# A change to a kernel

A Trainium2 kernel in raw Bass. Each change is traced through the code before it is run; then its result is given, and at the end why.

## The inputs

The reference program's inputs, by name, type and shape:

~~~text
x: float32 [4, 512, 512]
fside_BxS2xS2_0: float32 [4, 512, 512]
ctx_1024: float32 [4, 512, 256]
L0_attn_w_qa: float32 [512, 384]
L0_attn_q_norm_w: float32 [384]
L0_attn_w_qb: float32 [384, 3072]
L0_attn_w_kva: float32 [512, 192]
L0_attn_kv_norm_w: float32 [128]
L0_attn_w_kvb: float32 [128, 4096]
L0_attn_w_o: float32 [2048, 512]
L0_ffn_router_w: float32 [8, 512]
L0_ffn_w1: float32 [8, 512, 128]
L0_ffn_w2: float32 [8, 128, 512]
L0_ffn_w3: float32 [8, 512, 128]
~~~

## The kernel

This version passes the check below. Parts that the changes do not touch are left out, as marked.

~~~python
import concourse.bass as bass
from concourse import mybir
from contextlib import ExitStack
import math
B, L, D = 4, 512, 512
P = 128
TB = L // P
NT = B * TB
DC = D // P
H, DN, DR, DV = 16, 128, 64, 128
QL, KVL = 384, 128
QC = QL // P
# ... lines 13 to 20 left out
def decoder_layer(nc, x, fside, ctxw, w_qa, q_norm_w, w_qb, w_kva, kv_norm_w, w_kvb, w_o,
# ... lines 22 to 30 left out
    x1_dram = nc.dram_tensor("x_after_attention", (B, L, D), fp32, kind="Internal").ap()
    with es:
# ... lines 33 to 37 left out
        banks = [es.enter_context(nc.psum_tensor(f"bank{i}", [P, 512], fp32)) for i in range(8)]
# ... lines 39 to 61 left out
        WA = take(2 * DC * AW, fp16)
        WQ = take(2 * QC * H * DN, fp16)
        WR = take(2 * QC * H * DR, fp16)
# ... lines 65 to 116 left out
        SA = take(DC * AW)
# ... lines 118 to 152 left out
        bankb = [b_[:, :].bitcast(bf16) for b_ in banks]
# ... lines 154 to 170 left out
        def kr(par, kind, tok, n):
            return at(arena16, place_of(par) + (CT_N + CN_N + kind * L + tok), n)
# ... lines 173 to 182 left out
        def qr(par, kind, tok, n):
            return QR[:, (par * 3 + kind) * L + tok:(par * 3 + kind) * L + tok + n]
# ... lines 185 to 196 left out
        def walk(pair):
            for i in range(NPAIR):
                n = i // 2 + TB
                pair(i, i & 1, first=(i == 0), last=(i == NPAIR - 1),
                     prep=(n, (n >> 2) & 1, n & 3) if n < NT else None,
                     ahead=n + 1 if i & 1 and n + 1 < NT else None)
# ... lines 203 to 205 left out
        WF = [take(TB * D) for _ in range(2)]
# ... lines 207 to 212 left out
        WC = [take(TB * INNER) for _ in range(2)]
# ... lines 214 to 218 left out
        QXT = [take(DC * L, bf16) for _ in range(2)]
        QWT = [take(DC * L, bf16) for _ in range(2)]
        assert place[0] <= XA_AT
        place[0] = XA_AT + TB * D
        SG = [take(TB * INNER) for _ in range(2)]
        AG = [take(TB * INNER) for _ in range(2)]
        assert place[0] <= prepared
        place[0] = prepared
        moe = place[0]
        NX.append(take(TB * D))
        HF = [take(TB * D) for _ in range(2)]
        assert place[0] <= XN_AT
        place[0] = XN_AT
        XB += [take(TB * D), XA]
        assert place[0] <= CH_AT
        place[0] = CH_AT
        RWN = take(D)
        RT = take(DC * E)
        AMT = [t[:, 0:32] for t in sm]
        AM = [t[:, 32:40] for t in sm]
        SS, RS = [t[:, 40:44] for t in sm], [t[:, 44:48] for t in sm]
        XM, WM = [t[:, 48:52] for t in sm], [t[:, 52:56] for t in sm]
        IV = [(t[:, 56:60], t[:, 86:90]) for t in sm]
        q6, qmv, qcar = [sm[0][:, 60:84], take(24)], sm[1][:, 60:68], sm[1][:, 68:69]
        pcar = sm[0][:, 84:85]
        qeps, qrs = sm[1][:, 70:74], sm[1][:, 74:78]
        place[0] = moe
        MXT = take(D)
        XT32, XTB = take(D), take(D, bf16)
        MSG = [take(E * FF) for _ in range(2)]
# ... lines 249 to 255 stand in the diff
        (wf_in, wc_in, w1_in, w3_in, w2_in, rw_in, w_cast) = (
            sem(n) for n in ("wf_in", "wc_in", "w1_in", "w3_in", "w2_in", "rw_in", "w_cast"))
        x_in = [sem(f"x_in{b}") for b in range(B - 1)]
        late_const = sem("late_const")
        q_stat, q_agg, q_var, q_rstd, q_norm = (sem(n) for n in ("q_stat", "q_agg", "q_var", "q_rstd", "q_norm"))
        c_t, c_max, c_own, c_pow, c_inv, c_bc = (sem(n) for n in ("c_t", "c_max", "c_own", "c_pow", "c_inv", "c_bc"))
        x_q, x_t, x_te, w_q, w_t, w_te = (sem(n) for n in ("x_q", "x_t", "x_te", "w_q", "w_t", "w_te"))
        qx_r, qw_r, v_bc, l_mm, l_out = (sem(n) for n in ("qx_r", "qw_r", "v_bc", "l_mm", "l_out"))
        w_row, x_own, w_own = (sem(n) for n in ("w_row", "x_own", "w_own"))
        act_s, act_m, wsb_made, x2_made = sem("act_s"), sem("act_m"), sem("wsb_made"), sem("x2_made")
        rt_t, rt_made = sem("rt_t"), sem("rt_made")
        m_stat, m_agg, m_var, m_rstd, m_norm, m_t, m_t32, m_tb = (
            sem(n) for n in ("m_stat", "m_agg", "m_var", "m_rstd", "m_norm", "m_t", "m_t32", "m_tb"))
        m_sc, m_own, m_dz, m_ez, m_w = (sem(n) for n in ("m_sc", "m_own", "m_dz", "m_ez", "m_w"))
        m_x, m_silu, m_h, m_ht, m_hte, m_y, m_out, y_out = (
            sem(n) for n in ("m_x", "m_silu", "m_h", "m_ht", "m_hte", "m_y", "m_out", "y_out"))
        LIN = ((D, 0), (INNER, 1))
        def batch_of(r, u):
            return r * 2 + u
        def layer_of(r, l, u):
            return r * 4 + (l * 2 + u)
        HALVES = [(r, l, u) for r in range(B // 2) for l in range(2) for u in range(2)]
        def preceding(h):
            k = HALVES.index(h)
            return HALVES[k - 1] if k > 0 else None
        def succeeding(h):
            r, l, u = h
            return (r, 1, u) if l == 0 else ((r + 1, 0, u) if r + 1 < B // 2 else None)
        def out_bank(u, t):
            return banks[4 * u + (0, 1, 3, 2)[t]]
        def xall(n):
            return at(XB[n // TB], n % TB * D, D)
        def rounded_rows(l, u, kind):
            return QX[u] if kind == 0 else (WF[u] if l == 0 else WC[u]).bitcast(bf16)[:, 0:TB * D]
        def load_weights(sp, u, l, b, after=None):
            w, s, done = ((fside, WF, wf_in), (ctxw, WC, wc_in))[l]
            if after is not None:
                sp.wait_ge(w_t, after * TB + TB)
                sp.wait_ge(done, 32)
            sp.dma_start(s[u].rearrange("p (t n) -> p t n", t=TB),
                         w[b].rearrange("(t p) n -> p t n", p=P)).then_inc(done, 16)
        def load_rows(sp, b):
            sp.wait_ge(xa_out, 16 * (b + 1))
            sp.dma_start(XB[b].rearrange("p (t n) -> p t n", t=TB),
                         x1_dram[b].rearrange("(t p) n -> p t n", p=P)).then_inc(x_in[b], 16)
        def first_loads(sp):
            for k in range(4):
                sp.wait_ge(pt_in[k], 32 * NPAIR)
            sp.wait_ge(qn_mm, 2 * NPAIR)
            sp.wait_ge(r_mm, NPAIR)
            sp.wait_ge(cn_made, NT)
            load_rows(sp, 0)
            for u in range(2):
                load_weights(sp, u, 0, batch_of(0, u))
            load_rows(sp, 1)
            load_rows(sp, 2)
        def later_sync(sp):
            sp.wait_ge(y_mm, NPAIR)
            for u in range(2):
                load_weights(sp, u, 1, batch_of(0, u))
            for c in range(DC):
                sp.dma_start(W1S.rearrange("p (c e f) -> p c e f", c=DC, e=E)[:, c],
                             w1[:, c * P:(c + 1) * P, :].rearrange("e p f -> p e f")).then_inc(w1_in, 16)
            sp.dma_start(RWN[0:E, :], router_w).then_inc(rw_in, 16)
            for c in range(DC):
                sp.dma_start(W3S.rearrange("p (c e f) -> p c e f", c=DC, e=E)[:, c],
# ... lines 322 to 333 left out
            def store(n):
                sp.wait_ge(m_out, n + 1)
                sp.dma_start(out.rearrange("b l n -> (b l) n")[n * P:(n + 1) * P, :], xall(n)).then_inc(y_out, 16)
            for n in range(0, NT):
# ... lines 338 to 340 left out
            store(NT - 2)
            store(NT - 1)
            sp.wait_ge(y_out, 16 * NT)
        def later_pool(pool):
# ... lines 345 to 350 left out
                pool.tensor_tensor(qrs, qeps, half, ALU.pow).then_inc(q_rstd, 1)
                root(r, 0, u)
            def gate_product(r, u):
                for t in range(TB):
                    pool.wait_ge(act_s, (r * 2 + u) * TB + t + 1)
                    pool.tensor_tensor(AG[u][:, t * INNER:(t + 1) * INNER],
                                       SG[u][:, t * INNER:(t + 1) * INNER],
                                       HF[u][:, t * D + INNER:(t + 1) * D], ALU.mult).then_inc(act_m, 1)
            def residual(r, u):
                pool.wait_ge(l_out, layer_of(r, 1, u) * TB + TB)
                pool.tensor_tensor(pcar, half[:, 0:1], half[:, 0:1], ALU.mult)
                X = XB[batch_of(r, u)]
                pool.tensor_tensor(X, X, HF[u], ALU.add).then_inc(x2_made, 1)
            for u in range(2):
                first_root(0, u)
            for r, l, u in HALVES:
                if l == 0:
                    gate_product(r, u)
                    root(r, 1, u)
                else:
                    if r + 1 < B // 2:
                        first_root(r + 1, u)
                    if r + 1 < B // 2 or u == 0:
                        residual(r, u)
            pool.wait_ge(x2_made, B)
            for e in range(E):
                last = pool.memset(IOTA[:, e:e + 1], float(e))
# ... lines 378 to 384 stand in the diff
            rstd_of(0)
            second(0)
            rstd_of(1)
            rstd_of(2)
            second(1)
            for n in range(1, NT - 2):
                rstd_of(n + 2)
                second(n + 1)
            second(NT - 1)
        def later_act(act):
            act.preload_act_table_set("silu_and_others")
            def cast(dst, src, loaded):
                act.wait_ge(loaded, DC * 16)
                act.activation(dst, src, ACT.Copy).then_inc(w_cast, 1)
            def rows_of(l, u, kind):
                return (NX[u] if l == 0 else AG[u]) if kind == 0 else HF[u]
            def rounded(r, l, u, kind):
                wid, li = LIN[l][0], layer_of(r, l, u)
                made, own = ((x_q, x_own), (w_q, w_own))[kind]
                stride = wid if kind == 0 else D
                rows, iv = rows_of(l, u, kind), IV[u][kind]
                act.wait_ge(own, li * 4 + 4)
                for t in range(TB):
                    w = rows[:, t * stride:t * stride + wid]
                    act.activation(w, w, ACT.Copy, bias=ROUND, scale=iv[:, t:t + 1]).then_inc(made, 1)
            def whole(r, l, u, kind):
                wid, li = LIN[l][0], layer_of(r, l, u)
                made, done = ((x_q, qx_r), (w_q, qw_r))[kind]
                stride = wid if kind == 0 else D
                rows = rows_of(l, u, kind)
                for t in range(TB):
                    act.wait_ge(made, li * TB + t + 1)
                    act.activation(rounded_rows(l, u, kind)[:, t * D:t * D + wid], rows[:, t * stride:t * stride + wid],
                                   ACT.Copy, bias=-ROUND).then_inc(done, 1)
            def transposed(r, l, u, kind):
# ... lines 420 to 429 stand in the diff
                act.activation(WSB[u], banks[4 * u + 2][:, :], ACT.Copy).then_inc(wsb_made, 1)
            def silu(r, u):
                for t in range(TB):
                    act.wait_ge(l_out, layer_of(r, 0, u) * TB + t + 1)
                    act.activation(SG[u][:, t * INNER:(t + 1) * INNER], HF[u][:, t * D:t * D + INNER], ACT.Silu)\
                        .then_inc(act_s, 1)
            for h in HALVES:
                r, l, u = h
                prev = preceding(h)
                rounded(r, l, u, 0)
                whole(r, l, u, 0)
                rounded(r, l, u, 1)
                if prev is not None and prev[1] == 0:
                    silu(prev[0], prev[2])
                transposed(r, l, u, 0)
                whole(r, l, u, 1)
                output_scales(r, l, u)
                transposed(r, l, u, 1)
                if h == (0, 1, 0):
                    cast(W1B, W1S, w1_in)
                if h == (0, 1, 1):
# ... lines 451 to 456 stand in the diff
                act.activation(XT32, banks[0][:, :], ACT.Copy).then_inc(m_t32, 1)
            def silus(n):
                act.wait_ge(m_x, 2 * n + 1)
                if n >= 2:
                    act.wait_ge(m_h, n - 1)
# ... lines 462 to 473 stand in the diff
                k = [0]
                def link(ins):
                    k[0] += 1
                    assert k[0] <= per
                    ins.then_inc(sem_, 1)
                    dve.wait_ge(sem_, turn * per + k[0])
                return link
            def norm_stats(r, u, part):
                s = r * 2 + u
                if s < B - 1:
                    dve.wait_ge(x_in[s], 16)
                else:
                    dve.wait_ge(y_added, NPAIR)
                for t in range(part * TB // 2, (part + 1) * TB // 2):
                    last = dve.bn_stats(q6[u][:, 6 * t:6 * t + 6], xall(batch_of(r, u) * TB + t))
                last.then_inc(q_stat, 1)
            def norm_batch(r, u):
                s = r * 2 + u
                dve.wait_ge(q_stat, 2 * s + 2)
                dve.memset(qcar, 0.0)
                for t in range(TB):
                    last = dve.bn_aggr(qmv[:, 2 * t:2 * t + 2], q6[u][:, 6 * t:6 * t + 6])
                last.then_inc(q_agg, 1)
# ... lines 497 to 502 stand in the diff
                                      qmv[:, 2 * t:2 * t + 1], qrs[:, t:t + 1], ALU.subtract, ALU.mult)\
                        .then_inc(q_norm, 1)
            def scales(r, l, u, beside=None):
                wid, li = LIN[l][0], layer_of(r, l, u)
                c = wid // P
# ... lines 508 to 513 stand in the diff
                                      AX.X, ALU.max, apply_absolute_value=True).then_inc(c_bc, 1)
                dve.wait_ge(c_bc, li * 2 * TB + 2 * TB)
                for k in range(2):
                    last = dve.tensor_reduce(am[:, 4 * k:4 * k + c],
                                             AMT[u][:, 16 * k:16 * k + 16].rearrange("p (t c) -> p c t", c=4)[:, 0:c],
                                             AX.X, ALU.max)
                link(last)
                link(dve.tensor_scalar(am, am, 1e-6, None, ALU.max))
                link(dve.reciprocal(am[:, 4:4 + c], am[:, 4:4 + c]))
                dve.tensor_tensor(am[:, 0:c], am[:, 0:c], am[:, 4:4 + c], ALU.mult).then_inc(c_max, 1)
                if beside is not None:
                    norm_stats(*beside, 0)
                dve.wait_ge(c_pow, li + 1)
                link(dve.tensor_scalar(SS[u][:, 0:c], SS[u][:, 0:c], 1e-6, None, ALU.max))
                dve.reciprocal(RS[u][:, 0:c], SS[u][:, 0:c]).then_inc(c_inv, 1)
                if beside is not None:
                    norm_stats(*beside, 1)
            def quantise(r, l, u, kind):
                wid, li = LIN[l][0], layer_of(r, l, u)
                own_ = (x_own, w_own)[kind]
                vlink = chain(own_, li, 4)
                src = (NX[u] if l == 0 else AG[u]) if kind == 0 else (WF[u] if l == 0 else WC[u])
                dst, sc = ((src, XM[u]), (HF[u], WM[u]))[kind]
                m3 = src.rearrange("p (t n) -> p t n", t=TB)
                d3 = dst.rearrange("p (t n) -> p t n", t=TB)
                iv = IV[u][kind]
                dve.wait_ge(v_bc, li * 2 + 1 + kind)
                if l == 0 and kind == 1 and r > 0:
                    dve.wait_ge(x2_made, r * 2 - 1 + u)
                for t in range(TB):
                    last = dve.tensor_tensor(d3[:, t, 0:wid], m3[:, t, :], banks[4 * u + 2 + kind][:, 0:wid], ALU.mult)
                vlink(last)
                vlink(dve.tensor_reduce(sc, d3[:, :, 0:wid], AX.X, ALU.max, apply_absolute_value=True))
                vlink(dve.tensor_scalar(sc, sc, 1e-6, 1.0 / QMAX, ALU.max, ALU.mult))
                dve.reciprocal(iv, sc).then_inc(own_, 1)
            def outputs(r, l, u):
                li = layer_of(r, l, u)
                dve.wait_ge(wsb_made, li + 1)
                dve.wait_ge(qw_r, li * TB + TB)
                for t in range(TB):
                    dve.wait_ge(l_mm, li * TB + t + 1)
                    dve.scalar_tensor_tensor(out=HF[u][:, t * D:(t + 1) * D], in0=out_bank(u, t)[:, :],
                                             scalar=XM[u][:, t:t + 1], in1=WSB[u], op0=ALU.mult,
                                             op1=ALU.mult).then_inc(l_out, 1)
                if l == 1 and u == 1 and r + 1 == B // 2:
# ... lines 559 to 565 stand in the diff
                if prev is not None:
                    quantise(r, l, u, 0)
                quantise(r, l, u, 1)
                if prev is None:
                    scales(0, 0, 1)
                else:
                    outputs(*prev)
                    after = succeeding(prev)
                    if after is not None:
                        if after[1] == 0:
                            norm_batch(after[0], after[2])
                        scales(*after, beside=(1, after[2]) if after[0:2] == (0, 1) else None)
            outputs(*HALVES[-1])
            dve.wait_ge(x2_made, B)
            def stats(n):
# ... lines 581 to 597 stand in the diff
                link(dve.tensor_copy(SCO, banks[1][:, 0:E]))
                dve.memset(mcar2, 0.0)
                link(dve.max(MX, SCO))
                dve.tensor_tensor(DZ, MX[:, 1:2], MX[:, 0:1], ALU.subtract).then_inc(m_dz, 1)
                link(dve.max_index(IX, MX, SCO))
                link(dve.tensor_copy(IXF, IX))
                dve.wait_ge(m_ez, n + 1)
                link(dve.tensor_scalar(DEN, EZ, 1.0, None, ALU.add))
                link(dve.reciprocal(P1, DEN))
                link(dve.tensor_tensor(P2, P1, EZ, ALU.mult))
                dve.tensor_scalar(WV, IOTA, IXF[:, 0:1], P1, ALU.is_equal, ALU.mult)
                dve.tensor_scalar(WV2, IOTA, IXF[:, 1:2], P2, ALU.is_equal, ALU.mult).then_inc(m_w, 1)
                dve.wait_ge(m_w, 2 * n + 1)
                dve.tensor_tensor(WV, WV, WV2, ALU.add).then_inc(m_w, 1)
            def gate(n):
                dve.wait_ge(m_silu, n + 1)
                dve.wait_ge(m_x, 2 * n + 2)
                dve.wait_ge(m_w, 2 * n + 2)
                if not (n == 0):
                    dve.wait_ge(m_ht, 16 * n)
                for e in range(E):
                    o = (e % 4) * FF
                    last = dve.scalar_tensor_tensor(out=MH[:, e * FF:(e + 1) * FF],
                                                    in0=banks[4 + e // 4][:, o:o + FF], scalar=WV[:, e:e + 1],
                                                    in1=MSG[n % 2][:, e * FF:(e + 1) * FF], op0=ALU.mult, op1=ALU.mult)
                last.then_inc(m_h, 1)
            def add_out(n):
                dve.wait_ge(m_y, n + 1)
                dve.tensor_tensor(xall(n), banks[7][:, :], xall(n), ALU.add).then_inc(m_out, 1)
            dve.wait_ge(late_const, 1)
            dve.wait_ge(rt_t, 1)
            dve.tensor_copy(RT, banks[7][:, 0:DC * E]).then_inc(rt_made, 1)
            norm(0)
            route(0)
            norm(1)
            gate(0)
            norm(2)
            route(1)
            for n in range(1, NT - 2):
# ... lines 637 to 643 stand in the diff
            route(NT - 1)
            gate(NT - 1)
            add_out(NT - 2)
            add_out(NT - 1)
        def later_pe(pe, tail):
            def channels(r, l, u, kind):
                wid, li = LIN[l][0], layer_of(r, l, u)
                src = (NX[u] if l == 0 else AG[u]) if kind == 0 else (WF[u] if l == 0 else WC[u])
                if kind == 1:
                    pe.wait_ge(wf_in if l == 0 else wc_in, 32 * r + 32)
                for t in range(TB):
                    if kind == 1 and li >= 2:
                        pe.wait_ge(l_out, (li - 2) * TB + (1, 2, 4, 3)[t])
                    if kind == 0:
                        pe.wait_ge(q_norm if l == 0 else act_m, (r * 2 + u) * TB + t + 1)
                        pe.wait_ge(c_bc, li * 2 * TB + t + 1)
                    for q in range(wid // P):
                        last = pe.transpose(banks[4 * u + t][:, q * P:(q + 1) * P],
                                            src[:, t * wid + q * P:t * wid + (q + 1) * P], identf[:, :])
                    last.then_inc(c_t, 1)
            def spread(r, l, u):
                wid, li = LIN[l][0], layer_of(r, l, u)
                pe.wait_ge(c_inv, li + 1)
                for k, v in ((0, RS[u]), (1, SS[u])):
                    for q in range(wid // P):
                        last = pe.matmul(banks[4 * u + 2 + k][:, q * P:(q + 1) * P], v[:, q:q + 1].to_broadcast([P, P]),
                                         identf[:, :], start=True, stop=True)
# ... lines 671 to 685 stand in the diff
                li = layer_of(r, l, u)
                pe.wait_ge(w_own, li * 4 + 4)
                for q in range(TB):
                    last = pe.matmul(banks[4 * u + 2][:, q * P:(q + 1) * P], WM[u][:, q:q + 1].to_broadcast([P, P]),
                                     identf[:, :], start=True, stop=True)
# ... lines 691 to 697 stand in the diff
                    for q in range(c):
                        last = pe.matmul(out_bank(u, t)[:, :], QXT[u][:, q * L + t * P:q * L + (t + 1) * P],
                                         QWT[u][:, q * L:(q + 1) * L], start=(q == 0), stop=(q == c - 1))
                    last.then_inc(l_mm, 1)
            tail(channels, spread)
            for h in HALVES:
                prev = preceding(h)
                if prev is None:
                    after = (0, 0, 1)
                else:
                    layer(*prev)
                    after = succeeding(prev)
                if after is not None:
                    channels(*after, 1)
                quantised_t(*h, 0)
                if after is not None:
                    channels(*after, 0)
                row_scale(*h)
                quantised_t(*h, 1)
                if after is not None:
                    spread(*after)
            layer(*HALVES[-1])
            pe.wait_ge(rw_in, 16)
            pe.wait_ge(x2_made, B)
            for q in range(DC):
                last = pe.transpose(banks[7][:, q * E:(q + 1) * E], RWN[0:E, q * P:(q + 1) * P], identf[0:E, 0:E])
            last.then_inc(rt_t, 1)
            pe.wait_ge(rt_made, 1)
            pe.wait_ge(w_cast, 3)
            def front(n):
                pe.wait_ge(m_norm, n + 1)
                if not (n == 0):
                    pe.wait_ge(m_t32, n)
                for q in range(DC):
                    last = pe.transpose(banks[0][:, q * P:(q + 1) * P], MXT[:, q * P:(q + 1) * P], identf[:, :])
                last.then_inc(m_t, 1)
            def router(n):
# ... lines 735 to 737 left out
                for q in range(DC):
                    last = pe.matmul(banks[1][:, 0:E], XT32[:, q * P:(q + 1) * P], RT[:, q * E:(q + 1) * E],
                                     start=(q == 0), stop=(q == DC - 1))
                last.then_inc(m_sc, 1)
            def up(n):
                pe.wait_ge(m_tb, n + 1)
                for w, bank, freed in ((W1B, 2, m_silu), (W3B, 4, m_h)):
                    if n > 0:
                        pe.wait_ge(freed, n)
                    for k in range(2):
                        for q in range(DC):
                            o = q * E * FF + k * 512
                            last = pe.matmul(banks[bank + k][:, :], XTB[:, q * P:(q + 1) * P], w[:, o:o + 512],
                                             start=(q == 0), stop=(q == DC - 1))
# ... lines 752 to 765 left out
            for n in range(1, NT - 1):
# ... lines 767 to 770 left out
            up(NT - 1)
            down(NT - 2)
            down(NT - 1)
        block = es.enter_context(nc.Block())
        @block.sync
        def _(sp):
# ... lines 777 to 780 left out
            sp.dma_start(SA.rearrange("p (c n) -> p c n", c=DC)[:, :, 0:QL],
                         w_qa.rearrange("(c p) n -> p c n", p=P)).then_inc(wa_in, 16)
            sp.dma_start(SA.rearrange("p (c n) -> p c n", c=DC)[:, :, QL:AW],
# ... lines 784 to 801 left out
            def store_xa(b):
                sp.wait_ge(y_added, 8 * b + 8)
                dst = x1_dram[b] if isinstance(b, int) else x1_dram[bass.ds(b, 1)].rearrange("a l n -> (a l) n")
                sp.dma_start(dst.rearrange("(t p) n -> p t n", p=P),
# ... lines 806 to 816 left out
            for i in range(NPAIR):
                for g in range(8):
                    turn_probs(i, g)
                    if g == 3 and i % 2 == 0 and i // 2 + 5 < NT:
# ... lines 821 to 830 left out
        def _(pool):
# ... lines 832 to 850 left out
            def bias(G, g):
                pool.wait_ge(s_max, G + 1)
                k = g & 3
                pool.tensor_tensor(NB[:, k:k + 1], NEGM[:, k:k + 1], sc_exp, ALU.mult).then_inc(s_bias, 1)
            def rope_sin(i):
                pool.wait_ge(r_swap, i + 1)
                pool.tensor_tensor(RSW, RSW, SINT, ALU.mult).then_inc(r_sin, 1)
# ... lines 858 to 861 left out
            def rope_split(i, par):
                pool.wait_ge(r_own, i + 1)
                pool.tensor_tensor(QR[:, (par * 3 + 2) * L:(par * 3 + 3) * L], RT1, RHI, ALU.subtract).then_inc(r_split, 1)
            def pair(i, j, first=False, last=False, prep=None, ahead=None):
                G = 8 * i
                for g in range(8):
                    bias(G + g, g)
# ... lines 869 to 891 left out
            def split_out(h, hp):
                pool.wait_ge(ho_hi, h + 1)
                o, w = hp * 1024, HOF[:, hp * D:(hp + 1) * D]
                pool.tensor_scalar(w, at(SO, h * D, D), ainv[:, 4:5], None, ALU.mult).then_inc(ho_own, 1)
                pool.wait_ge(ho_own, h + 1)
                pool.tensor_tensor(HO[:, o + D:o + 2 * D], w, HO[:, o:o + D], ALU.subtract).then_inc(ho_lo, 1)
# ... lines 898 to 924 left out
        def _(act):
            act.preload_act_table_set("exp_and_others")
            def split_rope(k):
                src = SB.rearrange("p (c h n) -> p c h n", c=QC, h=H)[:, :, 8 * k:8 * k + 8, DN:DN + DR]
                dst = WR[:, 0:QC * H * DR].rearrange("p (c h n) -> p c h n", c=QC, h=H)[:, :, 8 * k:8 * k + 8, :]
                for c in range(QC):
                    last = act.activation(dst[:, c], src[:, c], ACT.Copy, scale=ainv[:, 3:4])
                last.then_inc(wr_hi, 1)
            def split_head(h, hp):
# ... lines 934 to 936 left out
                act.activation(HBT[:, hp * 768:hp * 768 + 384], banks[0][:, 0:384], ACT.Copy, scale=ainv[:, 3:4])
                for kv in range(2):
                    last = act.activation(HKT[:, hp * 512 + kv * 256:hp * 512 + kv * 256 + P],
                                          banks[1][:, kv * P:(kv + 1) * P], ACT.Copy, scale=ainv[:, 1 + kv:2 + kv])
                last.then_inc(hw_hi, 1)
            def split_out(h, hp):
                if not (h < 2):
                    act.wait_ge(hw_o, h - 1)
                act.activation(HO[:, hp * 1024:hp * 1024 + D], at(SO, h * D, D), ACT.Copy,
                               scale=ainv[:, 4:5]).then_inc(ho_hi, 1)
# ... lines 947 to 967 left out
            def prep_scale(n):
# ... lines 969 to 971 left out
                act.activation(CF[:, 0:QL], banks[P_BANK][:, 0:QL], ACT.Copy, scale=srq[:, 0:1])
                act.activation(CF[:, QL:QL + KVL], banks[Y_BANK][:, 0:KVL], ACT.Copy,
                               scale=srq[:, 1:2]).then_inc(cf_made, 1)
# ... lines 975 to 978 left out
            def exps(G, g):
# ... lines 980 to 984 left out
                act.activation(pf(k), banks[S_BANKS[G % 3]][:, 0:n], ACT.Exp, bias=NB[:, k:k + 1], scale=sc_exp,
# ... lines 986 to 1011 left out
            def pair(i, j, first=False, last=False, prep=None, ahead=None):
                G = 8 * i
# ... lines 1014 to 1058 left out
            def norm_weights(c):
# ... lines 1060 to 1062 left out
                act.activation(w, w, ACT.Copy, scale=qnw[:, c:c + 1]).then_inc(normed, 1)
            prep_hi(0)
            act.wait_ge(units, 1)
            act.activation(WA[:, 0:DC * AW], SA, ACT.Copy, scale=ainv[:, 0:1]).then_inc(wa_hi, 1)
# ... lines 1067 to 1117 left out
        def _(dve):
# ... lines 1119 to 1123 left out
            def units_of_latents():
# ... lines 1125 to 1129 left out
                own(dve.tensor_scalar(sc_kr, ainv[:, 1:2], amx[:, 0:1], None, ALU.mult))
                own(dve.tensor_scalar(ua2[:, 0:1], amx[:, 0:1], amx[:, 0:1], 1.0 / QL, ALU.mult, ALU.mult))
                dve.tensor_scalar(ua2[:, 1:2], amx[:, 0:1], amx[:, 0:1], 1.0 / KVL, ALU.mult, ALU.mult)\
# ... lines 1133 to 1135 left out
                dve.scalar_tensor_tensor(out=WA[:, DC * AW:2 * DC * AW], in0=SA, scalar=ainv[:, 0:1],
                                         in1=WA[:, 0:DC * AW], op0=ALU.mult, op1=ALU.subtract).then_inc(wa_lo, 1)
            def units_of_heads():
# ... lines 1139 to 1141 left out
                own(dve.tensor_scalar(sc_exp, uk, amx[:, 3:4], 1.0 / math.sqrt(DN + DR), ALU.mult, ALU.mult))
                dve.tensor_scalar(sc_y, amx[:, 2:3], amx[:, 4:5], 1.0 / PSCALE, ALU.mult, ALU.mult).then_inc(units, 1)
            def split_rope(k):
# ... lines 1145 to 1148 left out
                for c in range(QC):
                    last = dve.scalar_tensor_tensor(out=lo[:, c], in0=src[:, c], scalar=ainv[:, 3:4], in1=hi[:, c],
                                                    op0=ALU.mult, op1=ALU.subtract)
                last.then_inc(wr_lo, 1)
            def split_head(h, hp):
                dve.wait_ge(hw_hi, h + 1)
                o = hp * 768
                dve.scalar_tensor_tensor(out=HBT[:, o + 384:o + 768], in0=banks[0][:, 0:384], scalar=ainv[:, 3:4],
                                         in1=HBT[:, o:o + 384], op0=ALU.mult, op1=ALU.subtract)
                for kv in range(2):
                    o = hp * 512 + kv * 256
                    last = dve.scalar_tensor_tensor(out=HKT[:, o + P:o + 2 * P], in0=banks[1][:, kv * P:(kv + 1) * P],
                                                    scalar=ainv[:, 1 + kv:2 + kv], in1=HKT[:, o:o + P],
                                                    op0=ALU.mult, op1=ALU.subtract)
                last.then_inc(hw_lo, 1)
            def head_products(h, hp):
# ... lines 1165 to 1167 left out
                dve.tensor_tensor(q3l[:, :, h * DN:(h + 1) * DN], banks[2][:, 0:384].rearrange("p (c n) -> p c n", c=QC),
                                  q3[:, :, h * DN:(h + 1) * DN], ALU.subtract).then_inc(hw_ql, 1)
                dve.wait_ge(hw_oh, h + 1)
                dve.tensor_tensor(wo(1, h), banks[3][:, :], wo(0, h), ALU.subtract).then_inc(hw_ol, 1)
# ... lines 1172 to 1184 left out
            def prep_xn(n):
                dve.wait_ge(ln_rstd, n + 1)
                src = XA[:, n * D:(n + 1) * D] if n < TB else XT
                dve.tensor_scalar(XN, src, mv[:, 0:1], rstd, ALU.subtract, ALU.mult).then_inc(xn_made, 1)
            def prep_lo(n):
                dve.wait_ge(xn_hi, n + 1)
                dve.tensor_tensor(XH[:, D:2 * D], XN, XH[:, 0:D], ALU.subtract).then_inc(xn_lo, 1)
            def prep_var(n):
                dve.wait_ge(sq_done, n + 1)
                dve.tensor_scalar(sv[:, 0:1], ssq[:, 0:1], ua2[:, 0:1], 1e-6, ALU.mult, ALU.add)
                dve.tensor_scalar(sv[:, 1:2], ssq[:, 1:2], ua2[:, 1:2], 1e-6, ALU.mult, ALU.add).then_inc(sv_made, 1)
            def prep_srq(n):
                dve.wait_ge(srq_pow, n + 1)
                dve.tensor_scalar(srq, srq, amx[:, 0:1], None, ALU.mult).then_inc(srq_made, 1)
            def prep_rope(n, tile):
# ... lines 1200 to 1206 left out
                dve.tensor_tensor(KF[:, 0:DR], ps[:, KVL:KVL + DR], cos, ALU.mult)
                dve.tensor_tensor(KF[:, DR:DR + 32], ps[:, KVL + 32:KVL + 64], sin0, ALU.mult)
                dve.tensor_tensor(KF[:, DR + 32:DR + 64], ps[:, KVL:KVL + 32], sin1, ALU.mult).then_inc(kr_own, 1)
            def prep_rope_sum(n):
# ... lines 1211 to 1213 left out
                dve.tensor_scalar(KF[:, DR:2 * DR], KF[:, 0:DR], sc_kr, None, ALU.mult).then_inc(kr_own, 1)
# ... lines 1215 to 1219 left out
                dve.tensor_tensor(KN[:, DR:P], KF[:, DR:2 * DR], KN[:, 0:DR], ALU.subtract).then_inc(kr_made, 1)
            def prep_split(n):
# ... lines 1222 to 1227 left out
                dve.tensor_tensor(CH[:, 512:1024], CF, CH[:, 0:512], ALU.subtract).then_inc(ch_lo, 1)
# ... lines 1229 to 1240 left out
            def row_scale(G, g):
# ... lines 1242 to 1245 left out
                dve.tensor_scalar(R4[:, k:k + 1], RC[:, k:k + 1], PSCALE, None, ALU.mult).then_inc(s_r4, 1)
            def probs_hi(i, g):
# ... lines 1248 to 1251 left out
                dve.tensor_scalar(ph_part(k, 0), pf(k).rearrange("p (t c) -> p t c", c=P), R4[:, k:k + 1], None,
                                  ALU.mult).then_inc(s_hi, 1)
            def probs_lo(G, g):
                k = g & 3
                dve.wait_ge(s_hi, G + 1)
                dve.scalar_tensor_tensor(out=ph_part(k, 1), in0=pf(k).rearrange("p (t c) -> p t c", c=P),
                                         scalar=R4[:, k:k + 1], in1=ph_part(k, 0), op0=ALU.mult,
                                         op1=ALU.subtract).then_inc(s_lo, 1)
            def out_lo(Hd):
                gpar, slot = (Hd >> 3) & 1, Hd & 7
                dve.wait_ge(o_hi, Hd + 1)
                dve.tensor_tensor(ot(gpar, 1, slot, 0, L), banks[O_BANK][:, :], ot(gpar, 0, slot, 0, L),
                                  ALU.subtract).then_inc(o_lo, 1)
            def qn_lo_(Hd, h):
                dve.wait_ge(qn_hi, Hd + 1)
                dve.tensor_tensor(qn(h, 1, 0, L), banks[Q_BANK][:, :], qn(h, 0, 0, L), ALU.subtract).then_inc(qn_lo, 1)
            def rotate(i):
# ... lines 1269 to 1272 left out
                dve.tensor_tensor(RT1, banks[R_BANK][:, :], COST, ALU.mult).then_inc(r_rot, 1)
            def add_y(q):
# ... lines 1275 to 1277 left out
                dve.scalar_tensor_tensor(out=xa, in0=banks[Y_BANK][:, :], scalar=sc_y, in1=xa, op0=ALU.mult,
                                         op1=ALU.add).then_inc(y_added, 1)
            def pair(i, j, first=False, last=False, prep=None, ahead=None):
                G = 8 * i
# ... lines 1282 to 1385 left out
            def largest(dst, src):
                return dve.tensor_reduce(dst, src, AX.X, ALU.max, apply_absolute_value=True)
# ... lines 1388 to 1394 left out
            own(dve.tensor_scalar(SK, SK, knw, None, ALU.mult))
# ... lines 1396 to 1437 left out
                    prep_lo(2 + h // 4)
                if h in (1, 8):
                    prep_ln(3 + h // 8)
                    prep_xn(3 + h // 8)
                if h in (1, 10):
                    split_rope(h // 10)
                if h in (3, 7):
                    prep_var(n)
                    prep_rope(n, n)
                if h in (4, 8):
                    prep_srq(n)
                    prep_rope_sum(n)
                if h in (5, 9):
                    prep_split(n)
                if h == 6:
                    prep_out(2, 0, 2, Q_BANK)
                if h == 10:
                    prep_out(3, 0, 3, Q_BANK)
                    prep_lo(TB)
                if h == 13:
                    qn_lo_(0, 0)
                if h == 14:
                    rotate(0)
            walk(pair)
            row_scale(8 * NPAIR - 1, 7)
            probs_hi(NPAIR - 1, 7)
# ... lines 1464 to 1480 stand in the diff
            later_dve(dve, tail)
        @block.tensor
        def _(pe):
            pe.wait_ge(const_made, 12)
            def transpose_head(h):
                if h == 0:
                    pe.wait_ge(normed, QC)
                    pe.wait_ge(amax_done, 1)
                else:
                    pe.wait_ge(hw_lo, h)
                for c in range(QC):
                    o = c * H * (DN + DR) + h * (DN + DR)
                    pe.transpose(banks[0][:, c * P:(c + 1) * P], SB[:, o:o + DN], identf[:, :])
                for kv in range(2):
                    last = pe.transpose(banks[1][:, kv * P:(kv + 1) * P], at(SK, h * 256 + kv * P, P), identf[:, :])
                last.then_inc(hw_t, 1)
            def multiply_head(h, hp):
                pe.wait_ge(hw_lo, h + 1)
                if h > 0:
                    pe.wait_ge(hw_ql, h)
                bt, kt = HBT[:, hp * 768:(hp + 1) * 768], HKT[:, hp * 512:(hp + 1) * 512]
                for r in range(QC):
                    for n, (a, b) in enumerate(TRI):
                        last = pe.matmul(banks[2][:, r * P:(r + 1) * P], bt[:, (a * QC + r) * P:(a * QC + r + 1) * P],
                                         kt[:, b * P:(b + 1) * P], start=(n == 0), stop=(n == 2))
                last.then_inc(hw_q, 1)
                pe.wait_ge(ho_lo, h + 1)
# ... lines 1508 to 1518 left out
            def prep_mm(n):
                pe.wait_ge(xn_te, n + 1)
                for lo, wid, bank, done in ((0, QL, P_BANK, qa_mm), (QL, KVL + DR, Y_BANK, kv_mm)):
                    k = 0
                    for c in range(DC):
                        for a, b in TRI:
                            w = (b * DC + c) * AW + lo
                            last = pe.matmul(banks[bank][:, 0:wid], XNT[:, (a * DC + c) * P:(a * DC + c + 1) * P],
                                             WA[:, w:w + wid], start=(k == 0), stop=(k == 3 * DC - 1))
                            k += 1
                    last.then_inc(done, 1)
# ... lines 1530 to 1712 left out
            def tail(channels, spread):
                project(NPAIR - 4, range(GH))
                pe.wait_ge(s_exp, 8 * NPAIR)
                channels(0, 0, 0, 1)
                channels(0, 0, 0, 0)
                project(NPAIR - 3, range(GH))
                project(NPAIR - 2, range(GH))
                spread(0, 0, 0)
                project(NPAIR - 1, range(GH))
                pe.wait_ge(y_added, NPAIR)
            later_pe(pe, tail)
def rope_table():
# ... lines 1725 to 1731 left out
    scale = 0.1 * math.log(factor) + 1.0
    c, s = np.cos(ang) * scale, np.sin(ang) * scale
# ... lines 1734 to 1739 left out
def kernel(**inputs):
# ... lines 1741 to 1746 left out
    for name in _INS + ['rope_table']:
        a = rope_table() if name == 'rope_table' else _np.ascontiguousarray(inputs[name])
        arrays[f"in_{name}"] = a
        args.append(nc.dram_tensor(f"in_{name}", a.shape, _mybir.dt.from_np(a.dtype), kind="ExternalInput").ap())
    args.append(nc.dram_tensor("out_0", (B, L, D), _mybir.dt.float32, kind="ExternalOutput").ap())
# ... lines 1752 to 1754 left out
~~~

## The check

Each version is built for the chip and then run in the instruction-level simulator with its race detector on. The run must end, and the outputs must be finite and agree with the reference within bounds. A version can fail by a data race, a semaphore race, a deadlock, NaN or inf, wrong values, a read of memory that it has not written, or a refusal by the build. The simulator fills memory that was never written with NaN and refuses most reads of bytes that still belong to an earlier tile.

## Change 1, to the kernel above

~~~diff
--- before.py
+++ after.py
@@ -249,7 +249,8 @@
         MH = take(E * FF, bf16)
         MHT = [take(E * FF, bf16) for _ in range(2)]
         ms = take(100)
-        m6, mmv, mcar, meps, mrs = ms[:, 0:6], ms[:, 6:8], ms[:, 8:9], ms[:, 9:10], ms[:, 10:11]
+        m6, mmv, mcar, meps, mrs, mnr = (
+            ms[:, 0:6], ms[:, 6:8], ms[:, 8:9], ms[:, 9:10], ms[:, 10:11], ms[:, 11:12])
         SCO, MX, IXF, IOTA, WV, WV2 = (ms[:, 16 + 8 * k:24 + 8 * k] for k in range(6))
         IX = ms[:, 64:72].bitcast(u32)
         DZ, EZ, DEN, P1, P2, mcar2 = (ms[:, 72 + k:73 + k] for k in range(6))
@@ -378,7 +379,11 @@
             last.then_inc(late_const, 1)
             def rstd_of(n):
                 pool.wait_ge(m_var, n + 1)
+                if n > 0:
+                    pool.wait_ge(m_norm, n)
                 pool.tensor_tensor(mrs, meps, half[:, 0:1], ALU.pow).then_inc(m_rstd, 1)
+                pool.wait_ge(m_rstd, 2 * n + 1)
+                pool.tensor_scalar(mnr, mmv[:, 0:1], mrs, -1.0, ALU.mult, ALU.mult).then_inc(m_rstd, 1)
             def second(n):
                 pool.wait_ge(m_dz, n + 1)
                 pool.tensor_tensor(EZ, eone, DZ, ALU.pow).then_inc(m_ez, 1)
@@ -420,10 +425,10 @@
                 wid, li = LIN[l][0], layer_of(r, l, u)
                 c = wid // P
                 tr, te, dst = ((x_t, x_te, QXT), (w_t, w_te, QWT))[kind]
-                for t in range(TB):
-                    act.wait_ge(tr, li * TB + t + 1)
-                    act.activation(dst[u].rearrange("p (c q) -> p c q", c=DC)[:, 0:c, t * P:(t + 1) * P],
-                                   bankb[4 * u + t % 2][:, 0:wid].rearrange("p (c q) -> p c q", c=c),
+                for k in range(2):
+                    act.wait_ge(tr, li * TB + 2 * k + 2)
+                    act.activation(dst[u].rearrange("p (c t q) -> p t c q", c=DC, t=TB)[:, 2 * k:2 * k + 2, 0:c],
+                                   bankb[4 * u + k].rearrange("p (t c q) -> p t c q", t=2, c=DC)[:, :, 0:c],
                                    ACT.Copy).then_inc(te, 1)
             def output_scales(r, l, u):
                 act.wait_ge(w_row, layer_of(r, l, u) + 1)
@@ -451,6 +456,11 @@
                     cast(W3B, W3S, w3_in)
             act.wait_ge(w2_in, 16)
             act.activation(W2B, W1S, ACT.Copy).then_inc(w_cast, 1)
+            def apply(n):
+                act.wait_ge(m_rstd, 2 * n + 2)
+                if n > 0:
+                    act.wait_ge(m_t, n)
+                act.activation(MXT, xall(n), ACT.Identity, bias=mnr, scale=mrs).then_inc(m_norm, 1)
             def front(n):
                 act.wait_ge(m_t, n + 1)
                 act.activation(XTB, banks[0][:, :], ACT.Copy).then_inc(m_tb, 1)
@@ -462,12 +472,17 @@
                 for k in range(2):
                     last = act.activation(MSG[n % 2][:, k * 512:(k + 1) * 512], banks[2 + k][:, :], ACT.Silu)
                 last.then_inc(m_silu, 1)
+            apply(0)
             front(0)
+            apply(1)
             silus(0)
             front(1)
+            apply(2)
             for n in range(1, NT - 1):
                 silus(n)
                 front(n + 1)
+                if n + 2 < NT:
+                    apply(n + 2)
             silus(NT - 1)
         def later_dve(dve, tail):
             def chain(sem_, turn, per):
@@ -497,6 +512,8 @@
                 dve.wait_ge(q_agg, s + 1)
                 dve.tensor_scalar(qeps, qmv.rearrange("p (t a) -> p t a", a=2)[:, :, 1], 1e-5, None, ALU.add)\
                     .then_inc(q_var, 1)
+            def norm_rows(r, u):
+                s = r * 2 + u
                 dve.wait_ge(q_rstd, s + 1)
                 for t in range(TB):
                     dve.tensor_scalar(NX[u][:, t * D:(t + 1) * D], xall(batch_of(r, u) * TB + t),
@@ -508,6 +525,8 @@
                 link = chain(c_own, li, 4)
                 am = AM[u]
                 for t in range(2 * TB):
+                    if t == TB and l == 0 and r > 0:
+                        norm_rows(r, u)
                     a = (TB + t if t < TB else t - TB) * 4
                     dve.wait_ge(c_t, li * 2 * TB + t + 1)
                     dve.tensor_reduce(AMT[u][:, a:a + c], banks[4 * u + t % 4][:, 0:wid].rearrange("p (c q) -> p c q", c=c),
@@ -559,7 +578,7 @@
                     dve.wait_ge(l_out, li * TB + TB)
                     X = XB[batch_of(r, u)]
                     dve.tensor_tensor(X, X, HF[u], ALU.add).then_inc(x2_made, 1)
-            tail(norm_stats, norm_batch, scales, quantise)
+            tail(norm_stats, norm_batch, norm_rows, scales, quantise)
             for h in HALVES:
                 r, l, u = h
                 prev = preceding(h)
@@ -581,17 +600,13 @@
                 dve.bn_stats(m6, xall(n)).then_inc(m_stat, 1)
                 dve.wait_ge(m_stat, n + 1)
                 dve.memset(mcar, 0.0)
+                if n > 0:
+                    dve.wait_ge(m_rstd, 2 * n)
                 dve.bn_aggr(mmv, m6).then_inc(m_agg, 1)
                 dve.wait_ge(m_agg, n + 1)
                 dve.tensor_scalar(meps, mmv[:, 1:2], 1e-5, None, ALU.add).then_inc(m_var, 1)
-            def apply(n):
-                dve.wait_ge(m_rstd, n + 1)
-                if not (n == 0):
-                    dve.wait_ge(m_t, n)
-                dve.tensor_scalar(MXT, xall(n), mmv[:, 0:1], mrs, ALU.subtract, ALU.mult).then_inc(m_norm, 1)
             def norm(n):
                 stats(n)
-                apply(n)
             def route(n):
                 link = chain(m_own, n, 7)
                 dve.wait_ge(m_sc, n + 1)
@@ -637,7 +652,6 @@
                 gate(n)
                 stats(n + 2)
                 add_out(n - 1)
-                apply(n + 2)
                 route(n + 1)
             gate(NT - 2)
             add_out(NT - 3)
@@ -671,15 +685,13 @@
                     last.then_inc(v_bc, 1)
             def quantised_t(r, l, u, kind):
                 wid, li = LIN[l][0], layer_of(r, l, u)
-                made, done, te = ((qx_r, x_t, x_te), (qw_r, w_t, w_te))[kind]
+                made, done = ((qx_r, x_t), (qw_r, w_t))[kind]
                 for t in range(TB):
                     pe.wait_ge(made, li * TB + t + 1)
-                    if t >= 2:
-                        pe.wait_ge(te, li * TB + t - 1)
-                    elif kind == 1:
-                        pe.wait_ge(x_te, li * TB + TB)
+                    if kind == 1 and t % 2 == 0:
+                        pe.wait_ge(x_te, li * 2 + t // 2 + 1)
                     for q in range(wid // P):
-                        last = pe.transpose(bankb[4 * u + t % 2][:, q * P:(q + 1) * P],
+                        last = pe.transpose(bankb[4 * u + t // 2][:, t % 2 * D + q * P:t % 2 * D + (q + 1) * P],
                                             rounded_rows(l, u, kind)[:, t * D + q * P:t * D + (q + 1) * P], identb[:, :])
                     last.then_inc(done, 1)
             def row_scale(r, l, u):
@@ -691,7 +703,7 @@
                 last.then_inc(w_row, 1)
             def layer(r, l, u):
                 c, li = LIN[l][0] // P, layer_of(r, l, u)
-                pe.wait_ge(w_te, li * TB + TB)
+                pe.wait_ge(w_te, li * 2 + 2)
                 for t in range(TB):
                     if t == 3:
                         pe.wait_ge(wsb_made, li + 1)
@@ -1464,17 +1476,19 @@
             probs_lo(8 * NPAIR - 1, 7)
             out_lo(2 * NPAIR - 2)
             out_lo(2 * NPAIR - 1)
-            def tail(norm_stats, norm_batch, scales, quantise):
+            def tail(norm_stats, norm_batch, norm_rows, scales, quantise):
                 add_y(NPAIR - 5)
                 norm_stats(0, 0, 0)
                 norm_stats(0, 0, 1)
                 norm_batch(0, 0)
+                norm_rows(0, 0)
                 add_y(NPAIR - 4)
                 scales(0, 0, 0)
                 add_y(NPAIR - 3)
                 norm_stats(0, 1, 0)
                 norm_stats(0, 1, 1)
                 norm_batch(0, 1)
+                norm_rows(0, 1)
                 add_y(NPAIR - 2)
                 quantise(0, 0, 0, 0)
                 add_y(NPAIR - 1)
~~~

### Trace

1. Hunks in order.
- `mnr = ms[:, 11:12]`: a new column.
- Pool `rstd_of`: new wait on `m_norm`, second op writes `mnr`, two `m_rstd` increments per n.
- ACT `transposed`: two copies per call, from `bankb[4u+k]` holding two tiles; `x_te`/`w_te` rise by 2 per call, not 4.
- ACT gains `apply(n)`: writes `MXT`, reads `xall(n)`, `mnr`, `mrs`; calls inserted.
- DVE `norm_batch` loses its row pass to `norm_rows`, called inside `scales` at `t == TB` for `l == 0`, `r > 0`.
- DVE `stats` waits `m_rstd >= 2n`; DVE `apply` removed.
- PE `quantised_t`: bank `4u + t//2`, column offset `t%2*D`, new `x_te` wait; `layer` waits `w_te >= 2li+2`.
- Attention `tail`: `norm_rows` straight after `norm_batch`.

2. Constants: TB = 4, NT = 16, DC = 4, li runs 0..7. A bank viewed as bf16 has 1024 columns; PE's last column is 512 + 512 = 1024, inside it. ACT's view `t=2, c=DC` gives q = 128, element (t,c,q) at t·512 + c·128 + q, which equals PE's `t % 2 * D + q * P`. The destination `(c t q)` over DC·L = 2048 puts tile t at c·512 + t·128, where `layer` reads `q * L + t * P`. Both operands have three free dims; the Trainium skill, page SBUF — State Buffer, describes a 4-D operand layout whose later dims step within the partition, as these do. All runs start on 4-byte boundaries with even length. `mnr` lies between `mrs` (10) and `SCO` (16).

3. Counts on `x_te`, `w_te`. li = 0: ACT copy k=0 waits `x_t >= 2` (tiles 0, 1, bank 4u), k=1 waits `x_t >= 4` (bank 4u+1). PE kind 1 waits `x_te >= 1` at t=0 and `>= 2` at t=2; li = 3 gives 7, 8; li = 7 gives 15, 16, the total. `layer` waits `w_te >= 2, 8, 16` for the same li. Can ACT read bank 4u while PE writes it? PE writes tiles 2, 3 into 4u+1 while ACT reads 4u, and returns to 4u only after `x_te >= 2li+1`. The removed `t >= 2` wait guarded a reuse that no longer exists. `out_bank(u,0)`, `out_bank(u,1)` are overwritten only after `w_te >= 2li+2`, both copies. Kind 0's first write to 4u follows `qx_r`, which follows `x_own`, which follows DVE's reduces of those banks in `scales`; the bank pair is the same as before.

4. Is the deferred `norm_rows(1,u)` a deadlock? `scales` at t = 0..3 waits `c_t` for `channels(..., 1)`, which needs `wf_in` and `l_out >= (li-2)*4 + 4`; for li = 4 that is 12, delivered by `outputs(0,1,0)` just before. `norm_rows` then waits `q_rstd >= 3`; Pool's `first_root(1,0)` reaches that increment before `root`. `q_norm` reaches 9..12, releasing `channels(1,0,0,0)`, which also needs `c_bc >= 33..36`, given by t = 0..3. No cycle. `qmv` is next rewritten by `norm_batch(1,1)`, later on DVE and behind the `c_bc` wait of `scales(1,0,0)`; `qrs` by Pool's `first_root(1,1)`, behind `q_var`. `NX[u]` is written later than before, which only relaxes its earlier readers.

5. MoE progress. Pool order: rstd 0, second 0, rstd 1, rstd 2, second 1, rstd 3. ACT: apply 0, front 0, apply 1, silus 0, front 1, apply 2, silus 1, front 2, apply 3. DVE: stats 0, route 0, stats 1, gate 0, stats 2, route 1, gate 1, stats 3. `apply(1)` needs `m_rstd >= 4`: `rstd_of(1)` needs `m_var >= 2` (stats 1, after route 0, needing front 0) and `m_norm >= 1`. Met. `rstd_of(2)` needs stats 2 (after gate 0, silus 0, after apply 1) and `m_norm >= 2`. `apply(3)` follows front 2 and needs stats 3, after gate 1 and route 1, which needs `second(1)`, after `rstd_of(2)`. No cycle in the printed lines; PE's order lines 752 to 770 are left out. ACT calls apply 0..15, so `m_norm` ends at 16 and `m_rstd` at 32.

6. `mrs`, `mnr`, `mmv`, `meps`, `MXT`. `mnr` is first written by `rstd_of(0)` and read after `m_rstd >= 2`. Rewrite of both waits `m_norm >= n`. Pool's own read of `mrs` waits `m_rstd >= 2n+1`. `bn_aggr(mmv, ...)` for n waits `m_rstd >= 2n`, which covers Pool's read of `mmv`; `meps` is rewritten after it. `MXT` waits `m_t >= n`. Is the value `2n+2` ambiguous? Only Pool increments, and each increment is fenced from the next by a wait. Value: x·rstd + (−mean·rstd) equals the old expression. The Trainium skill, page ScalarE: Activation LUTs, puts identity in every table set and allows per-partition bias and scale.

7. `xall(n)`: ACT now reads it, DVE `add_out(n)` writes it after `m_y >= n+1`, which descends from PE `front(n)` and `m_norm >= n+1`. Its earlier writers are covered through `dve.wait_ge(x2_made, B)`, `m_var`, `m_rstd`.

8. Bank 0 in ACT `front(n)`: two reads, `XTB` then `XT32`; unchanged, PE waits `m_t32 >= n`.

9. `MXT = take(D)` sits at `moe`, the same bytes as `NX[1]` (`NX.append(take(TB * D))`); `XT32`, `XTB` follow. Who last touched `NX[1]`? DVE quantise, PE channels, ACT `rounded`/`whole` for (1,0,1). `apply(0)` follows the chain from `x2_made >= 4`, which descends from `l_out` of li = 7, hence from `qw_r`, later on ACT than those reads and ordered through PE. Covered.

10. Waits lost with the DVE `apply`: `m_rstd >= n+1` and `m_t >= n`. The DVE used to learn from them that Pool had read `meps` (replaced in step 6) and that PE `front(n-1)` was done. Does a DVE write lean on the second? `stats` writes `m6`: `bn_stats(n+1)` against `bn_aggr(n)`'s read, fenced by `dve.wait_ge(m_agg, n + 1)`. `mcar` memsets: n and n+1 are separated by `m_agg` wait on a later DVE instruction. `route` has `m_sc`, `gate` its four waits. New neighbours: `tensor_scalar(meps)` then `route` or `gate`, and `add_out` then `route`, disjoint bytes. `meps` for n+1 against its write for n: `m_rstd >= 2n+2` descends from `m_var >= n+1`.

11. Did PE lean on `m_norm` coming from DVE? `front(n)` writes bank 0, read only by ACT here. Formerly, for n >= 2, `m_norm >= n+1` implied DVE had finished `route(n-2)`, with its `tensor_copy(SCO, banks[1][:, 0:E])`, and `route(n-1)` was issued after `apply(n)`, so `m_norm >= n+1` ordered `router(n)` only behind `route(n-2)`. Now `m_norm >= n+1` descends from `m_var >= n+1`, stats n, also issued after `route(n-2)` and its `link` wait. The same knowledge passes, except `add_out(n-3)`, which preceded `apply(n)` but follows `stats(n)`: it reads bank 7, rewritten by `down(n-2)`. `down(n-2)` needs `gate(n-2)`'s output... `gate(n-2)` precedes `add_out(n-3)`, so that chain gives nothing; the guard of bank 7 lies in lines 752 to 765, left out, and the waits of `router` in lines 735 to 737, left out too.

12. Weighing: counts, banks and layouts close in steps 2, 3 and 6; no cycle appears. The riskiest new access is ACT's read of `mnr` and `mrs` against Pool's rewrite, closed by `pool.wait_ge(m_norm, n)`. One open point remains: if `down(n-2)` relied on `m_norm` to follow `add_out(n-3)`, bank 7 races; the printed lines do not show it. The forecast is a pass, with a data race the alternative.

Verdict before the run: it passes the check (chance of passing: 62 in 100).

### Result

The version passed the check. It also gave the right result on a Trainium2 chip.

## Why change 1 passed

A near version failed with a data race:

~~~text
PsumBankConflict: PSUM bank conflict (core 0): Activation READ(bank0) and the earlier PE WRITE(bank0) both use PSUM bank 0, partitions 0-31, and nothing orders them: the earlier instruction is PE instruction #4972 and engine Activation is only synchronized with PE instructions through #4964.
Prior Instruction I-15853 :  PE Matmult out=[dt.bfloat16@bank0_set+896:[[1024, 128], [1, 128]]] in=[dt.bfloat16@identb_set:[[128, 128], [1, 128]], dt.bfloat16@arena_set+60288:[[104800, 128], [1, 128]]] start_tensor_calc=True stop_tensor_calc=True is_transpose=True tile_size=(128, 128) tile_position=(0, 0)  update:S[x_t]++1
[cut]
~~~

From that version to this one:

~~~diff
--- before.py
+++ after.py
@@ -285,6 +285,4 @@
         def out_bank(u, t):
             return banks[4 * u + (0, 1, 3, 2)[t]]
-        def turned(u, t, wid):
-            return bankb[4 * u + t % 2][:, t // 2 * D:t // 2 * D + wid]
         def xall(n):
             return at(XB[n // TB], n % TB * D, D)
@@ -428,8 +426,8 @@
                 c = wid // P
                 tr, te, dst = ((x_t, x_te, QXT), (w_t, w_te, QWT))[kind]
-                for t in range(TB):
-                    act.wait_ge(tr, li * TB + t + 1)
-                    act.activation(dst[u].rearrange("p (c q) -> p c q", c=DC)[:, 0:c, t * P:(t + 1) * P],
-                                   turned(u, t, wid).rearrange("p (c q) -> p c q", c=c),
+                for k in range(2):
+                    act.wait_ge(tr, li * TB + 2 * k + 2)
+                    act.activation(dst[u].rearrange("p (c t q) -> p t c q", c=DC, t=TB)[:, 2 * k:2 * k + 2, 0:c],
+                                   bankb[4 * u + k].rearrange("p (t c q) -> p t c q", t=2, c=DC)[:, :, 0:c],
                                    ACT.Copy).then_inc(te, 1)
             def output_scales(r, l, u):
@@ -691,8 +689,8 @@
                 for t in range(TB):
                     pe.wait_ge(made, li * TB + t + 1)
-                    if kind == 1:
-                        pe.wait_ge(x_te, li * TB + t + 1)
+                    if kind == 1 and t % 2 == 0:
+                        pe.wait_ge(x_te, li * 2 + t // 2 + 1)
                     for q in range(wid // P):
-                        last = pe.transpose(turned(u, t, wid)[:, q * P:(q + 1) * P],
+                        last = pe.transpose(bankb[4 * u + t // 2][:, t % 2 * D + q * P:t % 2 * D + (q + 1) * P],
                                             rounded_rows(l, u, kind)[:, t * D + q * P:t * D + (q + 1) * P], identb[:, :])
                     last.then_inc(done, 1)
@@ -706,5 +704,5 @@
             def layer(r, l, u):
                 c, li = LIN[l][0] // P, layer_of(r, l, u)
-                pe.wait_ge(w_te, li * TB + TB)
+                pe.wait_ge(w_te, li * 2 + 2)
                 for t in range(TB):
                     if t == 3:
~~~

The riskiest place is the packing of two transposed tiles into one PSUM bank. The Trainium skill, page PSUM — Partial Sum Buffer, states that two engines on one bank and quadrant collide even at different columns, so PSUM is guarded by bank.

The near version put tile t in bank `4 * u + t % 2` at column `t // 2 * D`. ACT read tile 0 after `tr >= li * TB + 1`, while PE, with no `x_te` wait for kind 0, wrote tile 2 into columns 512 to 1023 of the same bank. The message shows a PE transpose at `bank0_set+896`, which is 512 + 3·128, the last block of tile 2, carrying `x_t++`, unordered with an ACT read of bank 0. That read is tile 0's copy. The write follows `qx_r` from ACT's `whole`, and from there until the MoE's `front(n)` ACT reads bank 0 only in the copies of tiles 0 and 2. Tile 2's copy waits `tr >= li * TB + 3`, which covers the write. The gap 4972 − 4964 = 8 matches the four transposes each of tiles 1 and 2. The original kernel was protected by `pe.wait_ge(te, li * TB + t - 1)` for `t >= 2`.

This version puts tiles 0, 1 in bank 4u and tiles 2, 3 in 4u+1. `act.wait_ge(tr, li * TB + 2 * k + 2)` holds each copy until both tiles of its bank are written. `pe.wait_ge(x_te, li * 2 + t // 2 + 1)` keeps kind 1 out of a bank until ACT has copied it, and `pe.wait_ge(w_te, li * 2 + 2)` does the same for `layer`.

The trace in hindsight. Step 3 decided it: it asked whether ACT reads bank 4u while PE writes it and closed the question with the `x_t` and `x_te` counts (li = 3: 7, 8; li = 7: 15, 16, recounted). No printed line falsifies the counts of step 3. Step 5 rested on PE's left-out order; step 11 on the left-out waits of `router` and `down`. The pass under the race detector settles both doubts for the checker: no cycle, and no unordered access to bank 7 between `add_out(n-3)` and `down(n-2)`. Step 12 named `mnr` and `mrs` as the riskiest access; the near version's failure points to the bank layout of step 3.

To carry over. When a change packs several PE outputs into one PSUM bank, check that the reader's wait covers every PE write to that bank, not only the columns it reads, and that PE returns to the bank only after the read has signalled.
